# A change to a kernel

A Trainium2 kernel in raw Bass. Each change is traced through the code before it is run; then its result is given, and at the end why.

## The inputs

The reference program's inputs, by name, type and shape:

~~~text
x: float32 [16, 128, 256]
ctx_512: float32 [16, 128, 64]
L0_attn_Wk: float32 [256, 256]
L0_attn_bk: float32 [256]
L0_attn_Wv: float32 [256, 256]
L0_attn_bv: float32 [256]
L0_attn_Wr: float32 [256, 256]
L0_attn_br: float32 [256]
L0_attn_Wo: float32 [256, 256]
L0_attn_bo: float32 [256]
L0_attn_tmk: float32 [1, 1, 256]
L0_attn_tmv: float32 [1, 1, 256]
L0_attn_tmr: float32 [1, 1, 256]
L0_attn_time_decay: float32 [256]
L0_attn_time_first: float32 [256]
L0_ffn_rn_pre1: float32 [256]
L0_ffn_rn_pre2: float32 [256]
L0_ffn_rn_post1: float32 [256]
L0_ffn_rn_post2: float32 [256]
L0_ffn_rn_post: float32 [256]
L0_ffn_w_gate: float32 [256, 1024]
L0_ffn_w_up: float32 [256, 1024]
L0_ffn_w_down: float32 [1024, 256]
L0_ffn_router_w: float32 [256, 8]
L0_ffn_router_scale: float32 [256]
L0_ffn_per_expert_scale: float32 [8]
L0_ffn_we_gate: float32 [8, 256, 128]
L0_ffn_we_up: float32 [8, 256, 128]
L0_ffn_we_down: float32 [8, 128, 256]
L1_attn_Wq: float32 [2048, 256]
L1_attn_Wk: float32 [512, 256]
L1_attn_Wv: float32 [512, 256]
L1_attn_Wo: float32 [256, 2048]
L1_attn_qn_w: float32 [128]
L1_attn_kn_w: float32 [128]
L1_xattn_Wq: float32 [256, 256]
L1_xattn_Wkv_expand: float32 [512, 64]
L1_xattn_Wout: float32 [256, 256]
L1_ffn_w_gate: float32 [1024, 256]
L1_ffn_w_up: float32 [1024, 256]
L1_ffn_w_down: float32 [256, 1024]
~~~

## The kernel

This version passes the check below. Parts that the changes do not touch are left out, as marked.

~~~python
from contextlib import ExitStack
import numpy as np
import concourse.bass as bass
from concourse import mybir
ALU = mybir.AluOpType
ACT = mybir.ActivationFunctionType
AX = mybir.AxisListType
F32 = mybir.dt.float32
BF16 = mybir.dt.bfloat16
F32R = mybir.dt.float32r
P = 128
NB = 16
D = 256
# ... lines 14 to 23 left out
Q_HEADS, KV_HEADS, HD = 32, 8, 8
# ... lines 25 to 55 left out
class Own:
    def __init__(self, engine, sem):
        self.engine, self.sem, self.n = engine, sem, 0
# ... lines 59 to 64 left out
    def again(self):
        self.wait()
        self.engine.sem_clear(self.sem)
# ... lines 68 to 77 left out
def load(nc, net):
# ... lines 79 to 95 left out
    for tile, source in ((net.gate0, dram["gate0"]), (net.up0, dram["up0"]), (net.down0, dram["down0"]),
                         (net.egate, dram["egate"]), (net.eup, dram["eup"]), (net.edown, dram["edown"])):
# ... lines 98 to 132 left out
def rwkv(nc, net, sem):
    with ExitStack() as ctx:
        def sb(name, shape, dt=F32):
            return ctx.enter_context(nc.sbuf_tensor(name, shape, dt))
        row_tile, dense = [P, KC * GB * ROW], [P, KC, GB * P]
        h_tok = sb("rw_h_tok", [P, GB, D])
        h_high, h_low = sb("rw_h_high", row_tile, F32R), sb("rw_h_low", row_tile, F32R)
        w_high = in_place(nc, "rw_w_high", net.places["wq"], [P, 3, 2, KC, D])
# ... lines 141 to 150 left out
        ps = ctx.enter_context(nc.psum_tensor("rw_psum", [P, 8, BANK], F32))
# ... lines 152 to 157 left out
        w_rounded, w_split = sem("rw_w_rounded"), sem("rw_w_split")
        normed = sem("rw_normed")
# ... lines 160 to 180 left out
        def tokens(tile, back=0, c=None):
            rows = tile[:, 0:KC * GB * ROW].rearrange("p (g w) -> p g w", w=ROW)[:, :, 1 - back:ROW - back]
# ... lines 183 to 185 left out
        def before(name, c=None):
# ... lines 187 to 196 left out
        def col(base, c):
            return net.fvec[:, base + c:base + c + 1]
# ... lines 199 to 215 left out
        def _(pe):
            def turn(g):
                pe.wait_ge(normed, g + 1)
                need(pe, added, GB * (g - 2))
                need(pe, lowered, KC * g)
                for c in range(KC):
                    for j in range(GB):
                        mm = pe.transpose(ps[:, c, j * P:j * P + P], h_tok[:, j, c * P:c * P + P], ident)
                mm.then_inc(turned, 1)
            def project(g, m):
                first = isinstance(g, int) and g == 0
                for oc in range(KC):
# ... lines 228 to 230 left out
                    for step, (w, h) in enumerate(((w_high, h_high), (w_low, h_high), (w_high, h_low))):
                        if first:
                            pe.wait_ge((w_rounded, w_split, w_split)[step], 2 * KC * (m + 1))
# ... lines 234 to 284 left out
        def _(act):
            own = Own(act, own_act)
            def round_w(m):
                act.wait_ge(net.in_rwkv[m], 16)
                for now in range(2):
                    for c in range(KC):
                        factor = col(TMK + 2 * m, c) if now else keep[:, KC * m + c:KC * m + c + 1]
                        act.activation(w_high[:, m, now, c, :], net.rwkv_w[:, m, c, :], ACT.Copy,
                                       scale=factor).then_inc(w_rounded, 1)
            def normalise(g):
                need(act, turned, g)
                for j in range(GB):
                    b = GB * g + j
                    h = act.activation(h_tok[:, j, :], net.x[:, b, :], ACT.Identity,
                                       bias=shift[:, bass.ds(b, 1)], scale=net.rstd[:, bass.ds(b, 1)])
                h.then_inc(normed, 1)
# ... lines 301 to 365 left out
        def _(dve):
# ... lines 367 to 436 left out
            def split_w(m):
                dve.wait_ge(net.in_rwkv[m], 16)
                for now in range(2):
                    for c in range(KC):
                        factor = col(TMK + 2 * m, c) if now else keep[:, KC * m + c:KC * m + c + 1]
                        dve.wait_ge(w_rounded, 2 * KC * m + KC * now + c + 1)
                        dve.scalar_tensor_tensor(w_low[:, m, now, c, :], net.rwkv_w[:, m, c, :], factor,
                                                 w_high[:, m, now, c, :].bitcast(F32), ALU.mult,
                                                 ALU.subtract).then_inc(w_split, 1)
# ... lines 446 to 514 left out
def gqa(nc, net, sem):
# ... lines 516 to 519 left out
    PARTS = 4
# ... lines 521 to 528 left out
    with ExitStack() as ctx:
        def sb(name, shape, dt=F32):
            return ctx.enter_context(nc.sbuf_tensor(name, shape, dt))
        h_tok, h_parts = sb("gq_h_tok", [P, 2, D]), sb("gq_h_parts", [P, U * 4, PARTS, HD], F32R)
# ... lines 533 to 540 left out
        ps = ctx.enter_context(nc.psum_tensor("gq_psum", [P, 8, BANK], F32))
# ... lines 542 to 548 left out
        normed = sem("gq_normed")
# ... lines 550 to 566 left out
        def _(sp):
# ... lines 568 to 576 left out
            for spent in net.spent:
                sp.sem_clear(spent)
        @block.gpsimd
        def _(pool):
# ... lines 581 to 586 left out
            def split_h(t, s):
                h = h_tok[:, s].rearrange("p (u d) -> p u d", d=HD).unsqueeze(2).broadcast_to([P, U * 4, 2, HD])
                pool.wait_ge(normed, t + 1)
# ... lines 590 to 711 left out
                    weigh(t, u)
                    if u in (0, 4) and not first:
                        take_out(t - 1, u // 4)
            for c in range(2):
                take_head(0, 0, c)
            pairs(act, one)
            take_out(NB - 1, 0)
            for u in range(U - LAG, U):
                take(NB - 1, 1, u)
            take_out(NB - 1, 1)
        @block.vector
        def _(dve):
            def normalise(t, s):
                need(dve, h_split, t - 1)
                dve.tensor_scalar(h_tok[:, s, :], net.x[:, t, :], net.mean_var[:, t, 0:1],
                                  net.rstd[:, bass.ds(t, 1)], ALU.subtract, ALU.mult).then_inc(normed, 1)
            def rows(u):
                return ps[:, u % 4, :].rearrange("p (j t) -> p j t", t=P)
            def maximum(t, u):
                dve.wait_ge(scored, U * t + u + 1)
                need(dve, shifted, U * t + u - 3)
                dve.tensor_reduce(top[:, u % 4, :], rows(u), AX.X, ALU.max).then_inc(topped, 1)
            def shift(t, s, u):
                dve.wait_ge(topped, U * t + u + 1)
                if not (isinstance(t, int) and t == 0 and u < RINGS):
                    bt, _, bu = earlier(t, s, u, RINGS, U)
                    dve.wait_ge(turned, unit(bt, bu) + 1)
                dve.tensor_tensor(weights[:, u % RINGS].rearrange("p (j t) -> p j t", t=P), rows(u),
                                  wide(top[:, u % 4, :], [P, 4, P]), ALU.subtract).then_inc(shifted, 1)
            def heads(c):
                return ps[:, O + c, :].rearrange("p (j g v) -> p g j v", j=4, v=VW)
            def invert(t, c):
                dve.wait_ge(out_turned, 2 * t + c + 1)
                dve.reciprocal(rsum[:, c], heads(c)[:, :, :, HD]).then_inc(inverted, 1)
            def divide(t, c):
                dve.wait_ge(inverted, 2 * t + c + 1)
                need(dve, added, t)
                dve.tensor_tensor(out[:, c], heads(c)[:, :, :, 0:HD], wide(rsum[:, c], [P, 4, 4, HD]),
                                  ALU.mult).then_inc(out_read, 1)
            def measure(t):
                dve.wait_ge(added, t + 1)
                dve.bn_stats(net.stats[:, t, :], net.x[:, t, :])
            def one(t, s, first, last):
                for u in range(U):
                    if u in (3, 7) and not first:
                        invert(t - 1, u // 4)
                    if u < U - 1:
                        maximum(t, u + 1)
                    elif not last:
                        maximum(t + 1, 0)
                    if u in (3, 7) and not first:
                        divide(t - 1, u // 4)
                    shift(t, s, u)
                    if u == 0 and not last:
                        if first:
                            dve.wait_ge(rstd_ready, 2)
                        normalise(t + 1, 1 - s)
                    if u == 5 and not (isinstance(t, int) and t < 2):
                        measure(t - 2)
            aggregate(dve, net, aggregated)
            dve.wait_ge(rstd_ready, 1)
            normalise(0, 0)
            maximum(0, 0)
            pairs(dve, one)
            for c in range(2):
                invert(NB - 1, c)
                divide(NB - 1, c)
            measure(NB - 2)
            measure(NB - 1)
def fold_ffn0(pool, net):
    pool.wait_ge(net.in_ffn0, 16 * 7)
    for c in range(KC):
        for tile, base, extra in ((net.gate0, PRE1, 1.0), (net.up0, PRE1, 1.0), (net.egate, PRE2, 1.0),
                                  (net.eup, PRE2, 1.0), (net.router_w, RSCALE, float(D) ** -0.5)):
            pool.tensor_scalar(tile[:, c, :], tile[:, c, :], net.fvec[:, base + c:base + c + 1], extra,
                               ALU.mult, ALU.mult)
def experts(nc, net, sem):
    STEPS = HC + EXPERTS
    with ExitStack() as ctx:
        def sb(name, shape, dt=F32):
# ... lines 792 to 797 stand in the diff
               "down0": net.down0, "edown": net.edown}
        w_high = {n: sb(f"ex_{n}_high", w.shape, F32R) for n, w in raw.items()}
        w_low = {n: in_place(nc, f"ex_{n}_low", net.places[n], w.shape) for n, w in raw.items()}
        dense, mixture = sb("ex_dense", [P, GB, D]), sb("ex_mixture", [P, GB, D])
        junk = sb("ex_junk", [P, D])
        squares, norm = sb("ex_squares", [P, 3, GB]), sb("ex_norm", [P, 3, GB])
        scratch, scratch2 = sb("ex_scratch", [P, NB]), sb("ex_scratch2", [P, NB])
        scratch3, eps = sb("ex_scratch3", [P, GB]), sb("ex_eps", [P, GB])
        prob, top = sb("ex_prob", [P, GB, EXPERTS]), sb("ex_top", [P, GB])
        above, equal = (sb(f"ex_{n}", [P, GB, EXPERTS, EXPERTS]) for n in ("above", "equal"))
        rank, share = sb("ex_rank", [P, GB, EXPERTS]), sb("ex_share", [P, GB, EXPERTS])
        total = sb("ex_total", [P, GB])
        ps = ctx.enter_context(nc.psum_tensor("ex_psum", [P, 8, BANK], F32))
        ROUTER = 6
        aggregated = sem("ex_aggregated")
        rstd_ready = sem("ex_rstd")
        normed = sem("ex_normed")
        turned = sem("ex_turned")
        taken = sem("ex_taken")
        h_split = sem("ex_h_split")
        w_rounded = sem("ex_w_rounded")
        w_split = sem("ex_w_split")
        routed = sem("ex_routed")
        logits_read = sem("ex_logits_read")
        prob_ready = sem("ex_prob_ready")
        gate_full, up_full = sem("ex_gate_full"), sem("ex_up_full")
        gelu_done = sem("ex_gelu_done")
        hidden_ready = sem("ex_hidden_ready")
        high_ready = sem("ex_high_ready")
        low_ready = sem("ex_low_ready")
        down_done = sem("ex_down_done")
        squared = sem("ex_squared")
        norm_ready = sem("ex_norm_ready")
        dense_ready = sem("ex_dense_ready")
        weighed = sem("ex_weighed")
        summed = sem("ex_summed")
        own_dve, own_pool = sem("ex_own_dve"), sem("ex_own_pool")
        block = ctx.enter_context(nc.Block("experts"))
        def down_bank(q):
            return 4 if q < HC or q % 2 == 1 else 6
        def parts(q):
            at = (q % HC) * P
            names = ("gate0", "up0", "down0") if q < HC else ("egate", "eup", "edown")
            of = [(w_high[n][:, :, at:at + P], w_low[n][:, :, at:at + P], raw[n][:, :, at:at + P])
                  for n in names[:2]]
            n = names[2]
            return of + [(w_high[n][:, q % HC, :], w_low[n][:, q % HC, :], raw[n][:, q % HC, :])]
        def row(name):
            return net.rows[:, ROWS[name]]
        @block.sync
        def _(sp):
            load_attn1(nc, net, ("wk", "wv", "wq", "wo"))
        @block.gpsimd
        def _(pool):
            own = Own(pool, own_pool)
            def link(instruction):
                own.wait(own.did(instruction))
            for of, count in ((slice(0, GB), GB), (slice(GB, NB), NB)):
                pool.wait_ge(aggregated, count)
                var, rstd, half = net.mean_var[:, of, 1], net.rstd[:, of], net.half[:, of]
                a, b = scratch[:, of], scratch2[:, of]
                link(inverse_root(pool, own, rstd, var, a, 1.0, LN_EPS, half))
                link(pool.tensor_tensor(a, rstd, rstd, ALU.mult))
                link(pool.tensor_tensor(a, a, var, ALU.mult))
                link(inverse_root(pool, own, b, a, a, 1.0, RMS_EPS, half))
                pool.tensor_tensor(rstd, rstd, b, ALU.mult).then_inc(rstd_ready, 1)
            def normalise(g, n):
                pool.wait_ge(squared, 3 * GB * g + GB * (n + 1))
                link(pool.tensor_tensor(scratch3[:], squares[:, n], eps[:], ALU.add))
                pool.tensor_tensor(norm[:, n], scratch3[:], net.half[:, 0:GB], ALU.pow).then_inc(norm_ready, 1)
# ... lines 868 to 873 stand in the diff
                    pool.tensor_tensor(lo, w, hi.bitcast(F32), ALU.subtract).then_inc(w_split, 1)
                if q == HC + 2:
                    normalise(0, 0)
            for n in (1, 2):
                normalise(0, n)
            with pool.Fori(1, NG) as g:
                for n in range(3):
                    normalise(g, n)
        @block.tensor
        def _(pe):
            ident = net.const[:, CONST["ident"]]
            def turn(g):
                pe.wait_ge(normed, g + 1)
                need(pe, hidden_ready, STEPS * g - 1)
                for c in range(KC):
                    for j in range(GB):
                        mm = pe.transpose(ps[:, c, j * P:j * P + P], h_tok[:, j, c * P:c * P + P], ident)
                mm.then_inc(turned, 1)
            def route(g):
                pe.wait_ge(taken, KC * (g + 1))
                need(pe, weighed, EXPERTS * g - 1)
                for j in range(GB):
                    for c in range(KC):
                        mm = pe.matmul(ps[:, ROUTER, j * EXPERTS:(j + 1) * EXPERTS],
                                       h_t[:, c, j * P:j * P + P], net.router_w[:, c, :],
                                       start=(c == 0), stop=(c == KC - 1))
                mm.then_inc(routed, 1)
            def gate_up(g, q):
                need(pe, hidden_ready, STEPS * g + q - 1)
                if isinstance(g, int) and g == 0:
                    pe.wait_ge(w_split, 3 * (q + 1))
                if q == 0:
                    pe.wait_ge(h_split, 2 * KC * g + KC)
                for m, full in enumerate((gate_full, up_full)):
                    hi, lo, _ = parts(q)[m]
                    for n, (w, h) in enumerate(((hi, h_high), (lo, h_high), (hi, h_low))):
                        if q == 0 and n == 2:
                            pe.wait_ge(h_split, 2 * KC * (g + 1))
                        for c in range(KC):
                            mm = pe.matmul(ps[:, 2 * (q % 2) + m, :], w[:, c, :], h[:, c, :],
                                           start=(n == 0 and c == 0), stop=(n == 2 and c == KC - 1))
                    mm.then_inc(full, 1)
            def down(g, q):
                pe.wait_ge(high_ready, STEPS * g + q + 1)
                if q == 0:
                    need(pe, weighed, EXPERTS * g)
                if q == HC:
                    pe.wait_ge(logits_read, g + 1)
                if q == HC + 1:
                    pe.wait_ge(dense_ready, GB * (g + 1))
                if q > HC + 1:
                    pe.wait_ge(weighed, EXPERTS * g + q - HC - 1)
                hi, lo, _ = parts(q)[2]
                for n, (h, w) in enumerate(((high, hi), (high, lo), (low, hi))):
                    if n == 2:
                        pe.wait_ge(low_ready, STEPS * g + q + 1)
                    for j in range(GB):
                        first = q >= HC or q == 0
                        mm = pe.matmul(ps[:, down_bank(q) + j // 2, (j % 2) * D:(j % 2) * D + D],
                                       h[:, q % 2, j * P:j * P + P], w,
                                       start=(first and n == 0 and j % 2 == 0), stop=(q >= HC - 1 and n == 2),
                                       skip_group_check=True)
                mm.then_inc(down_done, 1)
            def one(g, first, last):
                route(g)
                for q in range(STEPS):
                    gate_up(g, q)
                    if q > 0:
                        down(g, q - 1)
                if not last:
                    turn(g + 1)
# ... lines 945 to 948 stand in the diff
        def _(act):
            def take(g):
                act.wait_ge(turned, g + 1)
                need(act, up_full, STEPS * g)
                for c in range(KC):
                    act.activation(h_t[:, c, :], ps[:, c, :], ACT.Copy).then_inc(taken, 1)
                for c in range(KC):
                    act.activation(h_high[:, c, :], ps[:, c, :], ACT.Copy).then_inc(h_split, 1)
            def round_weights(q):
                for hi, _, w in parts(q):
                    act.activation(hi, w, ACT.Copy).then_inc(w_rounded, 1)
            def square(g, n, source):
                need(act, norm_ready, 3 * g + (n > 0))
                for j in range(GB):
                    if not (isinstance(g, int) and g == 0 and n == 0 and j == 0):
                        act.wait_ge(squared, 3 * GB * g + GB * n + j)
                    act.activation(junk[:], source(j), ACT.Square, scale=float(D) ** -0.5,
                                   accum_out=squares[:, n, j:j + 1]).then_inc(squared, 1)
            def one(g, first, last):
                for q in range(STEPS):
                    if first and q + 2 < STEPS:
                        round_weights(q + 2)
                    act.wait_ge(gate_full, STEPS * g + q + 1)
                    need(act, low_ready, STEPS * g + q - 1)
                    act.activation(gated[:, q % 2, :], ps[:, 2 * (q % 2), :],
                                   ACT.Gelu_apprx_tanh).then_inc(gelu_done, 1)
                    act.wait_ge(hidden_ready, STEPS * g + q + 1)
                    need(act, down_done, STEPS * g + q - 1)
                    act.activation(high[:, q % 2, :], gated[:, q % 2, :], ACT.Copy).then_inc(high_ready, 1)
                    if q == 1:
                        act.wait_ge(logits_read, g + 1)
                        act.activation(prob[:], prob[:], ACT.Exp).then_inc(prob_ready, 1)
                        if not first:
                            mixture_squares(g - 1)
                    if q == 4 and not first:
                        sum_squares(g - 1)
                    if q == HC:
                        act.wait_ge(down_done, STEPS * g + HC)
                        square(g, 0, lambda j: ps[:, 4 + j // 2, (j % 2) * D:(j % 2) * D + D])
                if not last:
                    take(g + 1)
            def mixture_squares(g):
                act.wait_ge(weighed, EXPERTS * (g + 1))
                square(g, 1, lambda j: mixture[:, j, :])
            def sum_squares(g):
                act.wait_ge(summed, GB * (g + 1))
                square(g, 2, lambda j: mixture[:, j, :])
            for q in range(2):
                round_weights(q)
            take(0)
            rounds(act, one)
            mixture_squares(NG - 1)
            sum_squares(NG - 1)
        @block.vector
        def _(dve):
            own = Own(dve, own_dve)
            def link(instruction):
                own.wait(own.did(instruction))
            def normalise(g):
                need(dve, turned, g)
                for j in range(GB):
                    b = GB * g + j
                    h = dve.tensor_scalar(h_tok[:, j, :], net.x[:, b, :], net.mean_var[:, b, 0:1],
                                          net.rstd[:, bass.ds(b, 1)], ALU.subtract, ALU.mult)
                h.then_inc(normed, 1)
            def read_logits(g):
                dve.wait_ge(routed, g + 1)
                logits = ps[:, ROUTER, 0:GB * EXPERTS].rearrange("p (j e) -> p j e", e=EXPERTS)
                link(dve.tensor_reduce(top[:], logits, AX.X, ALU.max))
                dve.tensor_tensor(prob[:], logits, wide(top[:], [P, GB, EXPERTS]),
                                  ALU.subtract).then_inc(logits_read, 1)
            def choose(g):
                dve.wait_ge(prob_ready, g + 1)
                shape = [P, GB, EXPERTS, EXPERTS]
                this, other = wide(prob[:], shape), prob[:].unsqueeze(2).broadcast_to(shape)
                first = net.const[:, CONST["before"]].rearrange("p (e f) -> p e f", f=EXPERTS)
                own.did(dve.tensor_tensor(above[:], other, this, ALU.is_gt))
                link(dve.tensor_tensor(equal[:], other, this, ALU.is_equal))
                link(dve.tensor_tensor(equal[:], equal[:], first.unsqueeze(1).broadcast_to(shape), ALU.mult))
                link(dve.tensor_tensor(above[:], above[:], equal[:], ALU.add))
                link(dve.tensor_reduce(rank[:], above[:], AX.X, ALU.add))
                link(dve.scalar_tensor_tensor(share[:], rank[:], float(TOP), prob[:], ALU.is_lt, ALU.mult))
# ... lines 1031 to 1135 left out
def windowed(nc, net, sem):
# ... lines 1137 to 1151 left out
    with ExitStack() as ctx:
        def sb(name, shape, dt=F32):
            return ctx.enter_context(nc.sbuf_tensor(name, shape, dt))
        h_tok, h_high = sb("wi_h_tok", [P, 2, D]), sb("wi_h_high", [P, 2, KC, P], F32R)
# ... lines 1156 to 1163 left out
        w_high = {n: sb(f"wi_w{n}_high", w.shape, F32R) for n, w in raw_w.items()}
# ... lines 1165 to 1172 left out
        ps = ctx.enter_context(nc.psum_tensor("wi_psum", [P, 8, BANK], F32))
# ... lines 1174 to 1180 left out
        normed = sem("wi_normed")
# ... lines 1182 to 1217 left out
        def take_low(engine, name, done):
            engine.wait_ge(w_rounded, PIECES.index(name) + 1)
            engine.tensor_tensor(piece(w_low, name), piece(raw_w, name), piece(w_high, name).bitcast(F32),
# ... lines 1221 to 1281 left out
        def _(pe):
            ident = net.const[:, CONST["ident"]]
            def turn_h(t, s):
                pe.wait_ge(normed, t + 1)
                need(pe, turned_p_taken, U * (t - 1))
                for c in range(KC):
                    mm = pe.transpose(ps[:, bank_of("h"), c * P:c * P + P], h_tok[:, s, c * P:c * P + P], ident)
# ... lines 1289 to 1322 left out
            def project(what, t, s, g):
# ... lines 1324 to 1331 left out
                hi, lo = piece(w_high, name), piece(w_low, name)
# ... lines 1333 to 1355 left out
            def project_out(t, g):
# ... lines 1357 to 1362 left out
                hi, lo = piece(w_high, f"o{g}"), piece(w_low, f"o{g}")
# ... lines 1364 to 1406 left out
        def _(act):
# ... lines 1408 to 1424 left out
            def take_high(name):
                act.activation(piece(w_high, name), piece(raw_w, name), ACT.Copy).then_inc(w_rounded, 1)
# ... lines 1427 to 1480 left out
        def _(dve):
# ... lines 1482 to 1484 left out
            def normalise(t, s):
                if not (isinstance(t, int) and t < 2):
                    dve.wait_ge(turned, number("h", t - 2) + 1)
                dve.tensor_scalar(h_tok[:, s, :], net.x[:, t, :], net.mean_var[:, t, 0:1],
                                  net.rstd[:, bass.ds(t, 1)], ALU.subtract, ALU.mult).then_inc(normed, 1)
# ... lines 1490 to 1609 left out
def cross(nc, net, sem):
# ... lines 1611 to 1622 left out
    with ExitStack() as ctx:
        def sb(name, shape, dt=F32):
            return ctx.enter_context(nc.sbuf_tensor(name, shape, dt))
        h_tok, h_t = sb("cr_h_tok", [P, 2, D]), sb("cr_h_t", [P, KC, P])
# ... lines 1627 to 1635 left out
        ps = ctx.enter_context(nc.psum_tensor("cr_psum", [P, 8, BANK], F32))
# ... lines 1637 to 1641 left out
        normed = sem("cr_normed")
# ... lines 1643 to 1667 left out
        def _(pool):
# ... lines 1669 to 1681 left out
            def split_ffn1(t):
                piece = bass.ds(t * P, P)
# ... lines 1684 to 1694 left out
        def _(pe):
            ident = net.const[:, CONST["ident"]]
            def turn_h(t, s):
                pe.wait_ge(normed, t + 1)
                if begun(t, 2):
                    pe.wait_ge(taken, number("p", t - 2, 2) + 1)
                for c in range(KC):
                    mm = pe.transpose(ps[:, bank_of("h"), c * P:c * P + P], h_tok[:, s, c * P:c * P + P], ident)
# ... lines 1703 to 1877 left out
        def _(dve):
# ... lines 1879 to 1881 left out
            def normalise(t, s):
                if begun(t, 2):
                    dve.wait_ge(turned, number("h", t - 2) + 1)
                dve.tensor_scalar(h_tok[:, s, :], net.x[:, t, :], net.mean_var[:, t, 0:1],
                                  net.rstd[:, bass.ds(t, 1)], ALU.subtract, ALU.mult).then_inc(normed, 1)
# ... lines 1887 to 1930 left out
def silu_ffn(nc, net, sem):
    with ExitStack() as ctx:
        def sb(name, shape, dt=F32):
            return ctx.enter_context(nc.sbuf_tensor(name, shape, dt))
        h_tok = sb("ff_h_tok", [P, GB, D])
# ... lines 1936 to 1939 left out
        ps = ctx.enter_context(nc.psum_tensor("ff_psum", [P, 8, BANK], F32))
# ... lines 1941 to 1943 left out
        normed = sem("ff_normed")
# ... lines 1945 to 1967 left out
        def _(pe):
            ident = net.const[:, CONST["ident"]]
            def turn(g):
                pe.wait_ge(normed, g + 1)
                need(pe, h_split, 2 * KC * g)
                for c in range(KC):
                    for j in range(GB):
                        mm = pe.transpose(ps[:, TURN + c, j * P:j * P + P], h_tok[:, j, c * P:c * P + P], ident)
# ... lines 1976 to 2034 left out
        def _(dve):
            def normalise(g):
                need(dve, turned, g)
                for j in range(GB):
                    b = GB * g + j
                    h = dve.tensor_scalar(h_tok[:, j, :], net.x[:, b, :], net.mean_var[:, b, 0:1],
                                          net.rstd[:, bass.ds(b, 1)], ALU.subtract, ALU.mult)
                h.then_inc(normed, 1)
# ... lines 2043 to 2073 left out
def decoder(nc, dram):
    with ExitStack() as ctx:
        def sb(name, shape, dt=F32):
            return ctx.enter_context(nc.sbuf_tensor(name, shape, dt))
# ... lines 2078 to 2080 left out
        def sem(name):
            return ctx.enter_context(nc.semaphore(name))
# ... lines 2083 to 2096 left out
        with ExitStack() as early:
# ... lines 2098 to 2100 left out
            net.gate0, net.up0 = early_sb("gate0", [P, KC, HIDDEN]), early_sb("up0", [P, KC, HIDDEN])
            net.egate, net.eup = early_sb("egate", [P, KC, HIDDEN]), early_sb("eup", [P, KC, HIDDEN])
            net.down0, net.edown = early_sb("down0", [P, HC, D]), early_sb("edown", [P, EXPERTS, D])
# ... lines 2104 to 2146 left out
def laid_out(inputs):
# ... lines 2148 to 2152 left out
    return {
# ... lines 2154 to 2161 left out
        "gate0": chunks(a["L0_ffn_w_gate"]), "up0": chunks(a["L0_ffn_w_up"]), "down0": chunks(a["L0_ffn_w_down"]),
        "egate": chunks(a["L0_ffn_we_gate"].transpose(1, 0, 2).reshape(D, -1)),
        "eup": chunks(a["L0_ffn_we_up"].transpose(1, 0, 2).reshape(D, -1)),
        "edown": a["L0_ffn_we_down"].transpose(1, 0, 2),
# ... lines 2166 to 2170 left out
def kernel(**inputs):
# ... lines 2172 to 2175 left out
    for name, a in laid_out(inputs).items():
        a = np.ascontiguousarray(a)
        arrays[f"in_{name}_dram"] = a
        dram[name] = nc.dram_tensor(f"in_{name}_dram", a.shape, mybir.dt.from_np(a.dtype), kind="ExternalInput").ap()
    dram["out"] = nc.dram_tensor("out_0_dram", (NB, P, D), F32, kind="ExternalOutput").ap()
# ... lines 2181 to 2183 left out
~~~

## The check

Each version is built for the chip and then run in the instruction-level simulator with its race detector on. The run must end, and the outputs must be finite and agree with the reference within bounds. A version can fail by a data race, a semaphore race, a deadlock, NaN or inf, wrong values, a read of memory that it has not written, or a refusal by the build. The simulator fills memory that was never written with NaN and refuses most reads of bytes that still belong to an earlier tile. The race detector takes semaphore waits and drains, with what follows from them, as order. Queue order serves between TensorE's matmuls and transposes, except in the row-tile case below; on another engine it does not order a compute instruction's write after an earlier compute instruction's read, whatever the distance. It also counts as data races, when nothing orders them, two engines on one PSUM bank and 32-partition quadrant, reads included; two matmuls from different row tiles of one tiling mode into one bank and quadrant; and two Pool instructions in which different Q7 cores both read or both write the same 16 partitions, the cores being counted from each operand's start partition. A wait on an engine's compute instruction covers its earlier compute instructions. Most reads of SBUF or PSUM bytes last written under another tensor's name are refused, padding included.

## Change 1, to the kernel above

~~~diff
--- before.py
+++ after.py
@@ -792,6 +792,9 @@
             return ctx.enter_context(nc.sbuf_tensor(name, shape, dt))
         h_tok, h_t = sb("ex_h_tok", [P, GB, D]), sb("ex_h_t", [P, KC, GB * P])
         h_high, h_low = sb("ex_h_high", [P, KC, GB * P], F32R), sb("ex_h_low", [P, KC, GB * P], F32R)
+        idx, back = sb("ex_idx", [P, 1], mybir.dt.int32), sb("ex_back", [P, D])
+        dummy, dummy2, dummy3 = sem("dummy"), sem("dummy2"), sem("dummy3")
+        slots = nc.dram_tensor("ex_slots", (23 * 256, D), F32, kind="Internal").ap()
         gated = sb("ex_gated", [P, 2, BANK])
         high, low = sb("ex_hidden_high", [P, 2, BANK], F32R), sb("ex_hidden_low", [P, 2, BANK], F32R)
         raw = {"gate0": net.gate0, "up0": net.up0, "egate": net.egate, "eup": net.eup,
@@ -868,6 +871,19 @@
                 own.again()
             link(pool.memset(eps[:], RMS_EPS))
             own.again()
+            pool.iota(idx[:], [[1, 1]], base=0, channel_multiplier=1).then_inc(dummy, 1)
+            pool.wait_ge(dummy, 1)
+            pool.wait_ge(normed, 1)
+            pool.memset(back[:], 0.0).then_inc(dummy, 1)
+            pool.wait_ge(dummy, 2)
+            for t in range(46):
+                pool.dma_start(slots[128 * t:128 * t + 128, :], back[:]).then_inc(dummy3, 16)
+            pool.wait_ge(dummy3, 16 * 46)
+            pool.sem_clear(dummy3)
+            pool.indirect_dma_start(slots[:], bass.IndirectOffsetOnAxis(ap=idx[:, 0:1], axis=0), h_tok[:, 0, :], None).then_inc(dummy3, 16)
+            pool.wait_ge(dummy3, 16)
+            pool.indirect_dma_start(back[:], None, slots[:], bass.IndirectOffsetOnAxis(ap=idx[:, 0:1], axis=0)).then_inc(dummy3, 16)
+            pool.wait_ge(dummy3, 32)
             for q in range(STEPS):
                 for m, (hi, lo, w) in enumerate(parts(q)):
                     pool.wait_ge(w_rounded, 3 * q + m + 1)
@@ -943,6 +959,13 @@
                 if not last:
                     turn(g + 1)
                 down(g, STEPS - 1)
+            pe.wait_ge(dummy, 1)
+            e = pe.value_load(idx[0:1, 0:1], min_val=0, max_val=7)
+            pe.wait_ge(w_split, 24)
+            pe.matmul(ps[:, 7, 0:128], w_high["gate0"][:, 0, 0:128], w_high["egate"][:, 0, bass.ds(e * P, P)], start=True, stop=True).then_inc(dummy2, 1)
+            pe.wait_ge(dummy2, 1)
+            pe.matmul(ps[:, 7, 0:256], w_high["egate"][:, 0, 0:P], w_high["edown"][:, bass.ds(e, 1), :], start=True, stop=True).then_inc(dummy2, 1)
+            pe.wait_ge(dummy2, 2)
             turn(0)
             rounds(pe, one)
         @block.scalar
~~~

### Trace

1. Hunks in order.
 - Hunk 1 allocates `idx` [P,1] int32 and `back` [P,D] in SBUF, semaphores `dummy`, `dummy2`, `dummy3`, and the internal DRAM tensor `slots` of (5888, 256) F32.
 - Hunk 2 (Pool, before the weight-split loop): an `iota` into `idx`, waits on `dummy` and `normed`, a `memset` of `back`, 46 DMAs from `back` to `slots`, a clear of `dummy3`, a scatter of `h_tok[:, 0, :]` into `slots`, and a gather from `slots` to `back`.
 - Hunk 3 (TensorE, before `turn(0)`): a wait on `dummy`, a `value_load` of `idx[0,0]` with bounds 0 to 7, `pe.wait_ge(w_split, 24)`, and two matmuls into PSUM bank 7 with `dummy2` counts.

2. Space and new names. `idx` needs 4 bytes per partition and `back` 256*4 = 1024 bytes. Growth is about 1 KiB; the full SBUF total cannot be formed from the printed lines. `slots` rows: 23*256 = 5888 = 46*128, so `slots[128*t:128*t+128, :]` ends exactly at 5888 for t = 45. That is in bounds.

3. Pool, iota and memset. `pool.iota(idx[:], [[1, 1]], base=0, channel_multiplier=1)` gives partition p the value p, so 0..127. `dummy` goes to 1 and `pool.wait_ge(dummy, 1)` orders it on Pool. Is `normed >= 1` reachable? DVE's `normalise(0)` uses `net.rstd`, which Pool finishes in the loop above with `rstd_ready`; that loop lies before the new lines. `normalise(0)` has `need(dve, turned, g)` with g = 0, so it needs no count from TensorE. The DVE lines that start it are left out, but the original `turn(0)` waits for the same `normed` value, so DVE must give it without waiting for `turned`. It could in principle depend on a Pool line after the insertion, but no printed DVE line before it asks for that. Pool passes.

4. Pool, DMAs. `back` is zeroed, `dummy` reaches 2 and is waited on before the 46 DMAs read it. Each adds 16 to `dummy3`; `pool.wait_ge(dummy3, 16 * 46)` asks for 736, the full sum, so all have landed. By the Trainium skill's DMA page only the full increment means all data has landed, and here the total is the full one. `sem_clear(dummy3)` comes after that wait on the same engine with nothing in flight. The scatter then brings 16, and the gather 32; each is waited for before the next use. The scatter's indices 0..127 are unique and below 5888. The gather overwrites `back` after the earlier reads of `back` have ended. Is `slots` written before the gather? Yes, by the 46 DMAs and the scatter.

5. Does the scatter's read of `h_tok[:, 0, :]` race with DVE's next write? DVE's `normalise(1)` waits for `turned >= 1`, which comes from `turn(0)` on TensorE. In the changed program `turn(0)` lies behind `pe.wait_ge(w_split, 24)`, and Pool increments `w_split` only after `pool.wait_ge(dummy3, 32)`. A write of `h_tok` before the scatter ends is therefore excluded by that chain.

6. TensorE, first wait. `pe.wait_ge(dummy, 1)` is met by the iota, and `e = pe.value_load(idx[0:1, 0:1], min_val=0, max_val=7)` loads 0, inside the bounds. `e` is zero, so the run-time slices begin at column 0 of `egate` and slot 0 of `edown`. Whether `bass.ds(e * P, P)` with a maximum of 7 stays inside `HIDDEN` rests on constants in left-out lines.

7. TensorE, second wait. Question: can `w_split` reach 24 before `turn(0)`? Its printed writer is Pool: `pool.tensor_tensor(lo, w, hi.bitcast(F32), ALU.subtract).then_inc(w_split, 1)`, three per step q, each after `pool.wait_ge(w_rounded, 3 * q + m + 1)`. So 24 needs q = 0..7, that is `w_rounded >= 24`.

8. The writer of `w_rounded` is ScalarE's `round_weights(q)`, three increments a call. The scalar block's order is:
 - `for q in range(2): round_weights(q)` gives `w_rounded` = 6;
 - `take(0)` begins with `act.wait_ge(turned, g + 1)`, so `turned >= 1`;
 - only then `rounds(act, one)`, where `if first and q + 2 < STEPS: round_weights(q + 2)` gives 9, 12, and so on.
 With `w_rounded` at 6, Pool completes q = 0 and q = 1, takes `w_split` to 6, then waits at q = 2, m = 0 for `w_rounded >= 7`.

9. Who gives `turned`? The printed increment is `mm.then_inc(turned, 1)` in TensorE's `turn(g)`. The changed order on TensorE is `pe.wait_ge(w_split, 24)`, two matmuls, then `turn(0)`. Hence TensorE waits for 24 with `w_split` at 6; Pool waits for `w_rounded` 7; ScalarE waits for `turned` 1; `turned` waits for TensorE. The four lines close a ring.

10. Could a hidden line break it? Lines 1031 to 1135 hold the rest of the DVE block. In the passing code `gate_up` at g = 0 waits `w_split, 3 * (q + 1)`, which matches exactly three increments per step from Pool. An extra source of `w_split` from DVE would let those waits pass early. Similarly, Pool's `3 * q + m + 1` matches ScalarE's three per call. The counts leave no room for another producer.

11. Even past `take(0)`, would 24 arrive? In `one(0)`, q = 0 rounds step 2 and then waits `gate_full >= 1`, which TensorE gives in `gate_up`, after `turn(0)` too. So at most 9 could come without TensorE moving further; the ring is closed at a second place.

12. Remaining places. The two matmuls read F32R weights on both sides and write bank 7, 128 and 256 fp32 columns, within one bank. ScalarE's copies of `gate0` into `w_high` would be done by 24. Whether `egate` and `edown` would be depends on `HC`, which is left out: `parts(q)` picks them only for q >= HC, so with HC = 8 the count 24 covers none of them. That read would come only after a wait that is never met.

13. Weighing. The ring of steps 7 to 9 holds on every schedule, since it needs only counts and each engine's program order. A refusal by the build over the range of the run-time slice (step 6) would be met earlier, but rests on unseen constants. The unwritten read of step 12 lies behind the blocked wait. The forecast is a deadlock: TensorE at `w_split` 24, Pool at `w_rounded` 7, ScalarE at `turned` 1.

Verdict before the run: it deadlocks (chance of passing: 3 in 100).

### Result

The version deadlocked.

~~~text
DeadlockException: Deadlock detected!
simulate(): machine quiescent with 33 timeline(s) still parked — deadlock:
  core 0 I-12482: parked on SemWait { wait: SyncWait { sync_type: semaphore, id: 176, ant_name: Some("ex_w_split"), wait_mode: sem_ge_imm, wait_value: Some(24), wait_reg: None }, receive_overhead_ns: 12 }
  core 0 I-3275: parked on SemWait { wait: SyncWait { sync_type: semaphore, id: 175, ant_name: Some("ex_w_rounded"), wait_mode: sem_ge_imm, wait_value: Some(7), wait_reg: None }, receive_overhead_ns: 35 }
  core 0 I-4925: parked on SemWait { wait: SyncWait { sync_type: semaphore, id: 172, ant_name: Some("ex_turned"), wait_mode: sem_ge_imm, wait_value: Some(1), wait_reg: None }, receive_overhead_ns: 8 }
[cut]
~~~

## Trying a fix

Steps 7 to 9 found this ring: TensorE is parked on `ex_w_split` 24, Pool on `ex_w_rounded` 7, ScalarE on `ex_turned` 1; the rest is cut. The probe must follow `rounds(pe, one)`, while `turn(0)` keeps step 5's scatter order through a reachable `w_split` count, 3.

~~~diff
--- before.py
+++ after.py
@@ -960,13 +960,15 @@
                     turn(g + 1)
                 down(g, STEPS - 1)
+            pe.wait_ge(w_split, 3)
+            turn(0)
+            rounds(pe, one)
             pe.wait_ge(dummy, 1)
             e = pe.value_load(idx[0:1, 0:1], min_val=0, max_val=7)
-            pe.wait_ge(w_split, 24)
+            pe.wait_ge(w_split, 3 * STEPS)
+            pe.wait_ge(weighed, EXPERTS * NG)
             pe.matmul(ps[:, 7, 0:128], w_high["gate0"][:, 0, 0:128], w_high["egate"][:, 0, bass.ds(e * P, P)], start=True, stop=True).then_inc(dummy2, 1)
             pe.wait_ge(dummy2, 1)
             pe.matmul(ps[:, 7, 0:256], w_high["egate"][:, 0, 0:P], w_high["edown"][:, bass.ds(e, 1), :], start=True, stop=True).then_inc(dummy2, 1)
             pe.wait_ge(dummy2, 2)
-            turn(0)
-            rounds(pe, one)
         @block.scalar
         def _(act):
~~~

The two `round_weights` calls before `take(0)` supply `w_split` 3, so `turn(0)` starts, and only after Pool's scatter. At the end `3 * STEPS` covers every rounded weight, `egate` and `edown` included. Bank 7 also holds expert sums, so `EXPERTS * NG` on `weighed` must cover their likely DVE readers in left-out lines. The main risk is a hidden reader or a fault that the deadlock concealed; a pass is expected. Chance of passing: 85 in 100.

The patched version failed with a semaphore race.

~~~text
SemaphoreRace: Pool (I-6339) drains, which waits for semaphore $168 dummy3 to reach 768, the software DGE's count for the DMAs it queued on it, but the semaphore is at 32 after being decremented or cleared by Pool (I-3253) without a dma_reset: on hardware Pool is still waiting (dma_reset the semaphore before clearing it).
~~~

### A second try, on top of the first

The first fault is gone: no deadlock is reported, and a fault that it hid now shows. Pool's software DGE counts what its DMAs add to `dummy3`: 46 times 16 is 736, the scatter makes 752 and the gather 768. Pool's later drain I-6339 waits for 768. Pool's clear I-3253, the change's `pool.sem_clear(dummy3)`, put the semaphore back to 0 with no `dma_reset`, so the scatter and gather brought it only to 32, and the drain would wait for ever on hardware. A repair must keep the semaphore in step with that count. Dropping the clear does so; the two later waits then need `16 * 47` and `16 * 48`, since 16 and 32 would already be met by the first 46 DMAs. No other printed line of the change clears a semaphore.

~~~diff
--- before.py
+++ after.py
@@ -880,9 +880,8 @@
                 pool.dma_start(slots[128 * t:128 * t + 128, :], back[:]).then_inc(dummy3, 16)
             pool.wait_ge(dummy3, 16 * 46)
-            pool.sem_clear(dummy3)
             pool.indirect_dma_start(slots[:], bass.IndirectOffsetOnAxis(ap=idx[:, 0:1], axis=0), h_tok[:, 0, :], None).then_inc(dummy3, 16)
-            pool.wait_ge(dummy3, 16)
+            pool.wait_ge(dummy3, 16 * 47)
             pool.indirect_dma_start(back[:], None, slots[:], bass.IndirectOffsetOnAxis(ap=idx[:, 0:1], axis=0)).then_inc(dummy3, 16)
-            pool.wait_ge(dummy3, 32)
+            pool.wait_ge(dummy3, 16 * 48)
             for q in range(STEPS):
                 for m, (hi, lo, w) in enumerate(parts(q)):
~~~

With no clear, `dummy3` climbs 736, 752, 768, which is the count that the drain expects. Each wait asks for the full total at its place, so the scatter follows the 46 writes and the gather follows the scatter. `w_split` still rises only after the gather, so `turn(0)` keeps its order. The remaining risk is another fault behind this one, such as the moved matmuls on bank 7 against a reader in left-out lines. Chance of passing: 87 in 100.

The patched version passed the check.

The pass confirms the reordering and the cumulative counts together, not each wait alone; it was not run on a chip. `pe.wait_ge(w_split, 3)` gives up overlap of `turn(0)` with Pool's DMAs, and `3 * STEPS` repeats `gate_up`. The `weighed` wait guesses at left-out readers. No printed line calls the drain I-6339 itself; its total of 768 is in the message and is also the sum of what the printed DMAs add to `dummy3`. "must follow" is too strong: rounding more weights before `take(0)` could also break the ring. "supply `w_split` 3" should read `w_rounded` 6; Pool supplies `w_split`.

## Why change 1 failed

By the code, a wait must not precede, on its own engine, an instruction that its increments depend on. Before the change `turn(0)` preceded every `w_split` wait, which stood in `gate_up`. The Trainium skill's page "Debugging Trainium Hangs" names unsatisfiable semaphore waits as a cause of hangs, so a chip would hang as well. The second rule is the message's: a semaphore that the software DGE counts for a later Pool drain needs a `dma_reset` before a clear, or that drain still waits for the old total; the kernel above had no such clear among its printed Pool lines.

The trace in hindsight. The forecast of a deadlock was right, and steps 7 to 9 decided it. Step 11 also holds: its 9 stands for the case in which `turned` had come. Step 3 rested on left-out DVE lines, and the result settles it, since Pool got past `pool.wait_ge(normed, 1)`. Step 6's doubt over the slice range is settled too, since the kernel built and ran.

Step 4 missed the second fault. It judged `sem_clear(dummy3)` by what was in flight, and nothing was, but it did not ask what total the later drain expects. The first try kept the clear and so met that fault. Step 12 stays open for the failing version; in the patched version the change's two matmuls read those weights only after `3 * STEPS` counts of `w_split`.

To carry over. When a wait is added to an engine's program, follow the awaited semaphore back through each engine's program order and check that no link needs an instruction queued behind that wait. When a semaphore that Pool's DMAs increment is cleared, check also the total that a later drain expects: either leave the clear out and count on, or `dma_reset` the semaphore first.
